# A change to a kernel

A Trainium2 kernel in Tile. Each change is traced through the code before it is run; then its result is given, and at the end why.

## The inputs

The reference program's inputs, by name, type and shape:

~~~text
x: float32 [4, 512, 512]
ctx_1024: float32 [4, 512, 256]
L0_attn_Wqkv_w: float32 [4096, 512]
L0_attn_Wqkv_b: float32 [4096]
L0_attn_lambda_q1: float32 [128]
L0_attn_lambda_k1: float32 [128]
L0_attn_lambda_q2: float32 [128]
L0_attn_lambda_k2: float32 [128]
L0_attn_subln_w: float32 [256]
L0_attn_out_w: float32 [512, 2048]
L0_attn_out_b: float32 [512]
L0_xattn_in_proj_w: float32 [512, 256]
L0_xattn_conv_w: float32 [512, 1, 4]
L0_xattn_conv_b: float32 [512]
L0_xattn_x_proj_w: float32 [48, 512]
L0_xattn_dt_proj_w: float32 [512, 16]
L0_xattn_dt_proj_b: float32 [512]
L0_xattn_A_log: float32 [512, 16]
L0_xattn_D: float32 [512]
L0_ffn_sw1: float32 [256, 512]
L0_ffn_swg: float32 [256, 512]
L0_ffn_sw2: float32 [512, 256]
L0_ffn_rw1: float32 [16, 256, 128]
L0_ffn_rwg: float32 [16, 256, 128]
L0_ffn_rw2: float32 [16, 128, 256]
L0_ffn_Wg: float32 [16, 512]
L0_ffn_Wdown: float32 [128, 512]
L0_ffn_Wup: float32 [512, 128]
L0_ffn_biases: float32 [16]
~~~

## The kernel

This version passes the check below.

~~~python
import math
from contextlib import ExitStack
import concourse.bass as bass
import concourse.tile as tile
from concourse import mybir
from concourse.masks import make_causal_mask, make_identity
from concourse._compat import with_exitstack
F32 = mybir.dt.float32
AF = mybir.ActivationFunctionType
ALU = mybir.AluOpType
AX = mybir.AxisListType
PSUM = bass.MemoryType.PSUM
DRAM = bass.MemoryType.DRAM
P = 128
B, S, HID = 4, 512, 512
NT = S // P
NH, NG, HD = 8, 4, 128
LAMBDA_INIT = 0.8 - 0.6 * math.exp(-0.3 * 1)
EPS = 1e-5
CTX, DI, NST, DTR, KC = 256, 512, 16, 16, 4
ND = DI // P
LAT, FH, NE, SCALE = 128, 256, 16, 2.5
NEG = -1e30
AHEAD = 1200
PER_UNIT, PER_EXPERT = 54 / 160, 19 / 37
def hurried(tc, steps, ahead):
    while True:
        with tc.high_priority(offset=ahead):
            try:
                next(steps)
            except StopIteration:
                return
        yield
def beside(main, side, per_main):
    owed = 0.0
    for _ in main:
        owed += per_main
        while owed >= 1:
            next(side, None)
            owed -= 1
@with_exitstack
def decoder_kernel(
    ctx: ExitStack,
    tc: tile.TileContext,
    x, xT, ctxT,
    wqkvT, bqkv, bv, lam4, subln, owT, ob,
    inT, convw, convb, xpT, dtT, dtb, alog, dskip,
    sw1T, swgT, sw2T, rw1T, rwgT, rw2T, wgT, wdT, wuT, gbias,
    out,
):
    nc = tc.nc
    const = ctx.enter_context(tc.tile_pool(name="const", bufs=1))
    small = ctx.enter_context(tc.tile_pool(name="small", bufs=4))
    dram = ctx.enter_context(tc.tile_pool(name="scratch", bufs=1, space=DRAM))
    sp = ctx.enter_context(tc.tile_pool(name="scan", bufs=1))
    wk_ = ctx.enter_context(tc.tile_pool(name="work", bufs=2))
    wp = ctx.enter_context(tc.tile_pool(name="weights", bufs=1))
    ps_s = ctx.enter_context(tc.tile_pool(name="ps_s", bufs=3, space=PSUM))
    ps_t = ctx.enter_context(tc.tile_pool(name="ps_t", bufs=1, space=PSUM))
    ps_o = ctx.enter_context(tc.tile_pool(name="ps_o", bufs=1, space=PSUM))
    ps_m = ctx.enter_context(tc.tile_pool(name="ps_m", bufs=2, space=PSUM))
    ps_x = ctx.enter_context(tc.tile_pool(name="ps_x", bufs=1, space=PSUM))
    def load(pool, shape, src, tag, name=None, bufs=None):
        t = pool.tile(shape, F32, tag=tag, name=name or tag, bufs=bufs)
        nc.sync.dma_start(out=t, in_=src)
        return t
    ident = const.tile([P, P], F32, tag="ident", name="ident")
    make_identity(nc, ident)
    mhalf = const.tile([P, NT], F32, tag="mhalf", name="mhalf")
    nc.gpsimd.memset(mhalf, -0.5)
    one = const.tile([P, 1], F32, tag="one", name="one")
    nc.gpsimd.memset(one, 1.0)
    res = [const.tile([P, NT, HID], F32, tag=f"res{b}", name=f"res{b}") for b in range(B)]
    bc_d = [dram.tile([2, NST, S], F32, tag=f"bc{b}", name=f"bc_d{b}") for b in range(B)]
    y_d = [dram.tile([P, ND, S], F32, tag=f"y{b}", name=f"y_d{b}") for b in range(B)]
    w_dr = [dram.tile([NE, S], F32, tag=f"w{b}", name=f"w_dr{b}") for b in range(B)]
    das = [const.tile([P, 2, S], F32, tag=f"da{k}", name=f"da{k}") for k in range(3)]
    for t in das:
        nc.gpsimd.memset(t[:, 1, 0:1], 0.0)
    def layernorm(src, dst):
        st = small.tile([P, NT, 6], F32, tag="ln_st", name="ln_st")
        mv = small.tile([P, NT, 2], F32, tag="ln_mv", name="ln_mv")
        ve = small.tile([P, NT], F32, tag="ln_ve", name="ln_ve")
        rs = small.tile([P, NT], F32, tag="ln_rs", name="ln_rs")
        nb = small.tile([P, NT], F32, tag="ln_nb", name="ln_nb")
        for i in range(NT):
            nc.vector.bn_stats(out=st[:, i, :], in_=src[:, i, :])
            nc.vector.bn_aggr(out=mv[:, i, :], in_=st[:, i, :])
        nc.vector.tensor_scalar(ve, mv[:, :, 1], EPS, None, ALU.add)
        nc.gpsimd.tensor_tensor(rs, ve, mhalf, ALU.pow)
        nc.vector.scalar_tensor_tensor(nb, mv[:, :, 0], -1.0, rs, ALU.mult, ALU.mult)
        for i in range(NT):
            nc.scalar.activation(
                dst[:, i, :], src[:, i, :], AF.Identity, bias=nb[:, i : i + 1], scale=rs[:, i : i + 1]
            )
    def load_qkv(g):
        q = slice(g * 512, (g + 1) * 512)
        k = slice(2048 + g * 256, 2048 + (g + 1) * 256)
        v = slice(3072 + g * 256, 3072 + (g + 1) * 256)
        wk = load(wp, [P, 4, 256], wqkvT[:, k].rearrange("(c p) n -> p c n", p=P), "wk")
        wv = load(wp, [P, 4, 256], wqkvT[:, v].rearrange("(c p) n -> p c n", p=P), "wv")
        wq = load(wp, [P, 4, 512], wqkvT[:, q].rearrange("(c p) n -> p c n", p=P), "wq")
        return wq, wk, wv
    def load_ow(g):
        return load(wp, [P, 4, HID], owT[g * 512 : (g + 1) * 512, :].rearrange("(c p) n -> p c n", p=P), "ow")
    def load_xT(b):
        return load(wk_, [P, 4, S], xT[b].rearrange("(c p) t -> p c t", p=P), "t8", "xT", bufs=1)
    xT0 = load_xT(0)
    w0 = load_qkv(0)
    bq = load(const, [P, 32], bqkv, "bq")
    w_in = load(const, [P, 2, DI], inT.rearrange("(c p) n -> p c n", p=P), "w_in")
    cw = load(const, [P, ND, KC], convw, "cw")
    cb = load(const, [P, ND], convb, "cb")
    cT0 = load(sp, [P, 2, S], ctxT[0].rearrange("(c p) t -> p c t", p=P), "pair", "cT", bufs=2)
    bvb = load(const, [P, NG * 256], bv.partition_broadcast(P), "bvb")
    w_xp = load(const, [P, ND, 48], xpT.rearrange("(c p) n -> p c n", p=P), "w_xp")
    w_dt = load(const, [DTR, DI], dtT, "w_dt")
    db = load(const, [P, ND], dtb, "db")
    dsk = load(const, [P, ND], dskip, "dsk")
    a_neg = load(const, [P, ND, NST], alog, "a_neg")
    nc.scalar.activation(a_neg, a_neg, AF.Exp)
    nc.vector.tensor_scalar(a_neg, a_neg, -1.0, None, ALU.mult)
    sub = load(const, [P, 2], subln, "sub")
    nc.vector.tensor_scalar(sub, sub, 1.0 - LAMBDA_INIT, None, ALU.mult)
    lt = load(sp, [P, 4 * HD], lam4.partition_broadcast(P), "xm", "lt", bufs=2)
    lt = lt.rearrange("p (a c d) -> p a c d", a=2, c=2)
    lp = sp.tile([P, 2, HD], F32, tag="xm", name="lp", bufs=2)
    ls = const.tile([P, 2], F32, tag="ls", name="ls")
    nlam = const.tile([P, 1], F32, tag="nlam", name="nlam")
    nc.vector.tensor_tensor(lp, lt[:, :, 0, :], lt[:, :, 1, :], ALU.mult)
    nc.vector.tensor_reduce(ls, lp, AX.X, ALU.add)
    nc.scalar.activation(ls, ls, AF.Exp)
    nc.vector.tensor_tensor(nlam, ls[:, 1:2], ls[:, 0:1], ALU.subtract)
    nc.vector.tensor_scalar(nlam, nlam, -LAMBDA_INIT, None, ALU.add)
    mask = const.tile([P, S], F32, tag="mask", name="mask")
    nc.gpsimd.memset(mask[:, : S - P], 0.0)
    make_causal_mask(nc, mask[:, S - P :], NEG)
    obb = load(wk_, [P, HID], ob.partition_broadcast(P), "pT", "obb")
    for b in range(B):
        nc.sync.dma_start(out=res[b], in_=x[b].rearrange("(i p) d -> p i d", p=P))
        nc.gpsimd.tensor_tensor(res[b], res[b], obb.unsqueeze(1).to_broadcast([P, NT, HID]), ALU.add)
    qk_scale = HD ** -0.5
    def project_T(dst, w, n, xTb, col):
        ps = ps_m.tile([P, S], F32, tag="mm", name="ps_qk")
        for c in range(4):
            nc.tensor.matmul(
                ps, lhsT=w[:, c, n * P : (n + 1) * P], rhs=xTb[:, c, :], start=(c == 0), stop=(c == 3)
            )
        nc.scalar.activation(dst, ps, AF.Identity, bias=bq[:, col : col + 1])
    def attention():
        for g in range(NG):
            wq, wk, wv = w0 if g == 0 else load_qkv(g)
            ow = load_ow(g)
            for b in range(B):
                xTb = xT0 if g == 0 and b == 0 else load_xT(b)
                kT = wk_.tile([P, 2, S], F32, tag="kT", name="kT")
                for c in range(2):
                    project_T(kT[:, c, :], wk, c, xTb, 16 + g * 2 + c)
                v = wk_.tile([P, NT, 256], F32, tag="v", name="v")
                for i in range(NT):
                    ps = ps_m.tile([P, S], F32, tag="mm", name="ps_v")
                    for c in range(4):
                        nc.tensor.matmul(
                            ps[:, :256], lhsT=xTb[:, c, i * P : (i + 1) * P], rhs=wv[:, c, :],
                            start=(c == 0), stop=(c == 3),
                        )
                    nc.vector.tensor_tensor(
                        v[:, i, :], ps[:, :256], bvb[:, g * 256 : (g + 1) * 256], ALU.add
                    )
                yield
                qTs = []
                for hh in range(2):
                    qT = wk_.tile([P, 2, S], F32, tag="qT", name="qT")
                    for c in range(2):
                        project_T(qT[:, c, :], wq, hh * 2 + c, xTb, (g * 2 + hh) * 2 + c)
                    qTs.append(qT)
                oTs = []
                for hh in range(2):
                    qT = qTs[hh]
                    o = wk_.tile([P, NT, 256], F32, tag="o", name="o")
                    ms = small.tile([P, NT], F32, tag="ms", name="ms")
                    for i in range(NT):
                        w = (i + 1) * P
                        nm = small.tile([P, 2], F32, tag="nm", name="nm")
                        sm = small.tile([P, 2], F32, tag="sm", name="sm")
                        e = wk_.tile([P, 2, S], F32, tag="e", name="e")
                        for c in range(2):
                            s = ps_s.tile([P, S], F32, tag="s", name="s")
                            nc.tensor.matmul(
                                s[:, :w], lhsT=qT[:, c, i * P : w], rhs=kT[:, c, :w], start=True, stop=True
                            )
                            nc.vector.tensor_tensor_reduce(
                                out=e[:, c, :w], in0=s[:, :w], in1=mask[:, S - w :], scale=-qk_scale, scalar=3e38,
                                op0=ALU.add, op1=ALU.min, accum_out=nm[:, c : c + 1],
                            )
                            nc.scalar.activation(
                                e[:, c, :w], e[:, c, :w], AF.Exp, bias=nm[:, c : c + 1], scale=-1.0,
                                accum_out=sm[:, c : c + 1],
                            )
                        rl = small.tile([P, 2], F32, tag="rl", name="rl")
                        cf = small.tile([P, 1], F32, tag="cf", name="cf")
                        nc.vector.reciprocal(rl, sm)
                        nc.vector.scalar_tensor_tensor(
                            cf, sm[:, 0:1], nlam, rl[:, 1:2], ALU.mult, ALU.mult
                        )
                        nc.vector.scalar_tensor_tensor(
                            e[:, 0, :w], e[:, 1, :w], cf, e[:, 0, :w], ALU.mult, ALU.add
                        )
                        pt = ps_t.tile([P, S], F32, tag="tr", name="pt")
                        for j in range(i + 1):
                            nc.tensor.transpose(
                                pt[:, j * P : (j + 1) * P], e[:, 0, j * P : (j + 1) * P], ident
                            )
                        pT = wk_.tile([P, S], F32, tag="pT", name="pT")
                        nc.scalar.copy(pT[:, :w], pt[:, :w])
                        po = ps_o.tile([P, 256], F32, tag="po", name="po")
                        for j in range(i + 1):
                            nc.tensor.matmul(
                                po, lhsT=pT[:, j * P : (j + 1) * P], rhs=v[:, j, :],
                                start=(j == 0), stop=(j == i),
                            )
                        nc.scalar.activation(o[:, i, :], po, AF.Copy, scale=rl[:, 0:1])
                        sq = wk_.tile([P, 256], F32, tag="sq", name="sq", bufs=1)
                        nc.scalar.activation(sq, o[:, i, :], AF.Square, accum_out=ms[:, i : i + 1])
                        yield
                    rs = small.tile([P, NT], F32, tag="rs", name="rs")
                    nc.vector.tensor_scalar(ms, ms, 1.0 / 256, EPS, ALU.mult, ALU.add)
                    nc.gpsimd.tensor_tensor(rs, ms, mhalf, ALU.pow)
                    for i in range(NT):
                        nc.scalar.activation(o[:, i, :], o[:, i, :], AF.Copy, scale=rs[:, i : i + 1])
                    oT = wk_.tile([P, 2, S], F32, tag="oT", name="oT")
                    for c in range(2):
                        pt = ps_t.tile([P, S], F32, tag="tr", name="pt_o")
                        for i in range(NT):
                            nc.tensor.transpose(
                                pt[:, i * P : (i + 1) * P], o[:, i, c * P : (c + 1) * P], ident
                            )
                        nc.scalar.activation(oT[:, c, :], pt, AF.Copy, scale=sub[:, c : c + 1])
                    oTs.append(oT)
                for i in range(NT):
                    ps = ps_m.tile([P, HID], F32, tag="mm", name="ps_out")
                    for c in range(4):
                        nc.tensor.matmul(
                            ps, lhsT=oTs[c // 2][:, c % 2, i * P : (i + 1) * P], rhs=ow[:, c, :],
                            start=(c == 0), stop=(c == 3),
                        )
                    nc.vector.tensor_tensor(res[b][:, i, :], res[b][:, i, :], ps, ALU.add)
                if g == NG - 1:
                    layernorm(res[b], res[b])
                yield
    def scan():
        turn = 0
        for b in range(B):
            cT = cT0 if b == 0 else load(
                sp, [P, 2, S], ctxT[b].rearrange("(c p) t -> p c t", p=P), "pair", "cT", bufs=2
            )
            y = sp.tile([P, ND, S], F32, tag="y", name="y")
            dt = sp.tile([P, ND, S], F32, tag="dt", name="dt")
            du = sp.tile([P, ND, S], F32, tag="du", name="du")
            for d in range(ND):
                ps = ps_x.tile([P, S], F32, tag="x", name="ps_in")
                for c in range(2):
                    nc.tensor.matmul(
                        ps, lhsT=w_in[:, c, d * P : (d + 1) * P], rhs=cT[:, c, :], start=(c == 0), stop=(c == 1)
                    )
                xm = sp.tile([P, S + KC - 1], F32, tag="xm", name="xm", bufs=2)
                nc.gpsimd.memset(xm[:, : KC - 1], 0.0)
                nc.scalar.copy(xm[:, KC - 1 :], ps)
                cv = dt[:, d, :]
                nc.vector.tensor_scalar(
                    cv, xm[:, :S], cw[:, d, 0:1], cb[:, d : d + 1], ALU.mult, ALU.add
                )
                for k in range(1, KC):
                    nc.vector.scalar_tensor_tensor(
                        cv, xm[:, k : k + S], cw[:, d, k : k + 1], cv, ALU.mult, ALU.add
                    )
            yield
            nc.scalar.activation(du, dt, AF.Sigmoid)
            nc.gpsimd.tensor_tensor(y, dt, du, ALU.mult)
            ps = ps_x.tile([P, S], F32, tag="x", name="ps_x")
            for d in range(ND):
                nc.tensor.matmul(
                    ps[:48, :], lhsT=w_xp[:, d, :], rhs=y[:, d, :], start=(d == 0), stop=(d == ND - 1)
                )
            xd = sp.tile([48, S], F32, tag="xd", name="xd")
            nc.scalar.copy(xd, ps[:48, :])
            nc.sync.dma_start(out=bc_d[b].rearrange("t n l -> (t n) l"), in_=xd[DTR:48, :])
            yield
            low = []
            for d in range(ND):
                ps = ps_x.tile([P, S], F32, tag="x", name="ps_dt")
                nc.tensor.matmul(
                    ps, lhsT=w_dt[:, d * P : (d + 1) * P], rhs=xd[:DTR, :], start=True, stop=True
                )
                t = du[:, d, :]
                nc.scalar.activation(t, ps, AF.Abs, bias=db[:, d : d + 1])
                nc.vector.tensor_scalar(dt[:, d, :], ps, db[:, d : d + 1], 0.0, ALU.add, ALU.max)
                nc.scalar.activation(t, t, AF.Exp, scale=-1.0)
                if d % 2 == 0:
                    low.append(sp.tile([P, 2, S], F32, tag="h", name="lo", bufs=3))
                lo = low[-1][:, d % 2, :]
                nc.vector.tensor_scalar(lo, t, 1.0, -1.0, ALU.add, ALU.add)
                nc.vector.tensor_tensor(lo, t, lo, ALU.subtract)
            nc.scalar.activation(du, du, AF.Ln, bias=one)
            for d in range(ND):
                nc.gpsimd.tensor_tensor(du[:, d, :], du[:, d, :], low[d // 2][:, d % 2, :], ALU.add)
                nc.gpsimd.tensor_tensor(dt[:, d, :], dt[:, d, :], du[:, d, :], ALU.add)
                nc.gpsimd.tensor_tensor(du[:, d, :], dt[:, d, :], y[:, d, :], ALU.mult)
                nc.vector.tensor_scalar(y[:, d, :], y[:, d, :], dsk[:, d : d + 1], None, ALU.mult)
            for n in range(NST):
                bc = sp.tile([P, 2, S], F32, tag="pair", name="bc", bufs=2)
                nc.sync.dma_start(out=bc, in_=bc_d[b][:, n, :].partition_broadcast(P))
                for d in range(0, ND, 2):
                    h = sp.tile([P, 2, S], F32, tag="h", name="h", bufs=3)
                    nc.vector.tensor_tensor(
                        h, du[:, d : d + 2, :], bc[:, 0:1, :].to_broadcast([P, 2, S]), ALU.mult
                    )
                    da = das[turn % 3]
                    turn += 1
                    nc.scalar.activation(da[:, 0, :], dt[:, d, :], AF.Exp, scale=a_neg[:, d, n : n + 1])
                    nc.scalar.activation(
                        da[:, 1, 1:], dt[:, d + 1, 1:], AF.Exp, scale=a_neg[:, d + 1, n : n + 1]
                    )
                    hf = h.rearrange("p a t -> p (a t)")
                    nc.vector.tensor_tensor_scan(
                        hf, da.rearrange("p a t -> p (a t)"), hf, 0.0, ALU.mult, ALU.add
                    )
                    nc.vector.tensor_tensor(h, h, bc[:, 1:2, :].to_broadcast([P, 2, S]), ALU.mult)
                    nc.vector.tensor_tensor(y[:, d : d + 2, :], y[:, d : d + 2, :], h, ALU.add)
                yield
            nc.sync.dma_start(out=y_d[b], in_=y)
    def glu(pg, ph, dst):
        r = wk_.tile([P, S], F32, tag="e", name="relu")
        nc.scalar.activation(r, pg, AF.Relu)
        nc.scalar.activation(r, r, AF.Square)
        nc.vector.tensor_tensor(dst, r, ph, ALU.mult)
    def prologue(b):
        yb = load(wk_, [P, ND, S], y_d[b], "t8", "yb", bufs=1)
        for i in range(NT):
            sg = wk_.tile([P, HID], F32, tag="pT", name="sg")
            nc.scalar.activation(sg, res[b][:, i, :], AF.Sigmoid)
            nc.gpsimd.tensor_tensor(sg, sg, res[b][:, i, :], ALU.mult)
            nc.vector.tensor_tensor(yb[:, i, :], yb[:, i, :], sg, ALU.mult)
        for i in range(NT):
            pt = ps_t.tile([P, HID], F32, tag="tr", name="pt_y")
            for d in range(ND):
                nc.tensor.transpose(pt[:, d * P : (d + 1) * P], yb[:, d, i * P : (i + 1) * P], ident)
            nc.vector.tensor_tensor(res[b][:, i, :], res[b][:, i, :], pt, ALU.add)
        layernorm(res[b], res[b])
        x2T = wk_.tile([P, 4, S], F32, tag="t8", name="x2T", bufs=1)
        for c in range(4):
            pt = ps_t.tile([P, S], F32, tag="tr", name="pt_x")
            for i in range(NT):
                nc.tensor.transpose(pt[:, i * P : (i + 1) * P], res[b][:, i, c * P : (c + 1) * P], ident)
            nc.scalar.copy(x2T[:, c, :], pt)
        pl = ps_m.tile([P, S], F32, tag="mm", name="ps_gate")
        for i in range(NT):
            for c in range(4):
                nc.tensor.matmul(
                    pl[:, i * NE : (i + 1) * NE], lhsT=x2T[:, c, i * P : (i + 1) * P], rhs=w_g[:, c, :],
                    start=(c == 0), stop=(c == 3),
                )
        pr = small.tile([P, NT, NE], F32, tag="pr", name="pr")
        nc.scalar.activation(pr.rearrange("p i e -> p (i e)"), pl[:, : NT * NE], AF.Sigmoid)
        sc = small.tile([P, NT, NE], F32, tag="sc", name="sc")
        nc.vector.tensor_tensor(sc, pr, gb.unsqueeze(1).to_broadcast([P, NT, NE]), ALU.add)
        m8 = small.tile([P, NT, 8], F32, tag="m8", name="m8")
        rp = small.tile([P, NT, NE], F32, tag="rp", name="rp")
        for i in range(NT):
            nc.vector.max(out=m8[:, i, :], in_=sc[:, i, :])
            nc.vector.match_replace(
                out=rp[:, i, :], in_to_replace=m8[:, i, :], in_values=sc[:, i, :], imm_value=-3e38
            )
        nc.vector.tensor_tensor(rp, rp, sc, ALU.not_equal)
        nc.vector.tensor_tensor(pr, pr, rp, ALU.mult)
        sp_ = small.tile([P, NT], F32, tag="sp", name="sp")
        nc.vector.tensor_reduce(sp_, pr, AX.X, ALU.add)
        nc.vector.reciprocal(sp_, sp_)
        nc.vector.scalar_tensor_tensor(
            pr, pr, SCALE, sp_.unsqueeze(2).to_broadcast([P, NT, NE]), ALU.mult, ALU.mult
        )
        pt = ps_t.tile([P, S], F32, tag="tr", name="pt_w")
        for i in range(NT):
            nc.tensor.transpose(pt[:NE, i * P : (i + 1) * P], pr[:, i, :], ident)
        wT = wk_.tile([NE, S], F32, tag="sq", name="wT", bufs=1)
        nc.scalar.copy(wT, pt[:NE, :])
        nc.sync.dma_start(out=w_dr[b], in_=wT)
        ps = ps_m.tile([P, S], F32, tag="mm", name="ps_lat")
        for c in range(4):
            nc.tensor.matmul(ps, lhsT=w_d[:, c, :], rhs=x2T[:, c, :], start=(c == 0), stop=(c == 3))
        xl = wk_.tile([P, S], F32, tag="kT", name="xl")
        nc.scalar.copy(xl, ps)
        sh = wk_.tile([P, 2, S], F32, tag="v", name="sh")
        for k in range(2):
            pg = ps_s.tile([P, S], F32, tag="s", name="pg_s")
            for c in range(4):
                nc.tensor.matmul(
                    pg, lhsT=w_sg[:, c, k * P : (k + 1) * P], rhs=x2T[:, c, :], start=(c == 0), stop=(c == 3)
                )
            ph = ps_s.tile([P, S], F32, tag="s", name="ph_s")
            for c in range(4):
                nc.tensor.matmul(
                    ph, lhsT=w_s1[:, c, k * P : (k + 1) * P], rhs=x2T[:, c, :], start=(c == 0), stop=(c == 3)
                )
            glu(pg, ph, sh[:, k, :])
        return xl, sh
    sc_steps = scan()
    beside(hurried(tc, attention(), AHEAD), sc_steps, PER_UNIT)
    w_g = load(wp, [P, 4, NE], wgT.rearrange("(c p) n -> p c n", p=P), "w_g")
    gb = load(wp, [P, NE], gbias.partition_broadcast(P), "gb")
    w_d = load(wp, [P, 4, LAT], wdT.rearrange("(c p) n -> p c n", p=P), "w_d")
    w_sg = load(wp, [P, 4, FH], swgT.rearrange("(c p) n -> p c n", p=P), "wk", "w_sg")
    w_s1 = load(wp, [P, 4, FH], sw1T.rearrange("(c p) n -> p c n", p=P), "wv", "w_s1")
    w_s2 = load(wp, [P, 2, HID], sw2T.rearrange("(c p) n -> p c n", p=P), "wq", "w_s2")
    w_u = load(wp, [P, HID], wuT, "ow", "w_u")
    def feed():
        ahead = prologue(0)
        yield
        for b in range(B):
            xl, sh = ahead
            pa = ps_o.tile([P, S], F32, tag="po", name="pa")
            for e in range(NE):
                if e == NE // 4 and b + 1 < B:
                    ahead = prologue(b + 1)
                w_e = wp.tile([P, 3, FH], F32, tag="w_e", name="w_e", bufs=2)
                nc.sync.dma_start(out=w_e[:, 0, :], in_=rwgT[:, e, :])
                nc.sync.dma_start(out=w_e[:, 1, :], in_=rw1T[:, e, :])
                nc.sync.dma_start(out=w_e[:, 2, :].rearrange("p (k n) -> p k n", k=2), in_=rw2T[:, e, :, :])
                wb = wk_.tile([P, S], F32, tag="qT", name="wb")
                nc.sync.dma_start(out=wb, in_=w_dr[b][e, :].partition_broadcast(P))
                xw = wk_.tile([P, S], F32, tag="oT", name="xw")
                nc.gpsimd.tensor_tensor(xw, xl, wb, ALU.mult)
                for k in range(2):
                    pg = ps_s.tile([P, S], F32, tag="s", name="pg")
                    nc.tensor.matmul(pg, lhsT=w_e[:, 0, k * P : (k + 1) * P], rhs=xl, start=True, stop=True)
                    ph = ps_s.tile([P, S], F32, tag="s", name="ph")
                    nc.tensor.matmul(ph, lhsT=w_e[:, 1, k * P : (k + 1) * P], rhs=xw, start=True, stop=True)
                    ht = wk_.tile([P, S], F32, tag="o", name="ht")
                    glu(pg, ph, ht)
                    nc.tensor.matmul(
                        pa, lhsT=w_e[:, 2, k * LAT : (k + 1) * LAT], rhs=ht,
                        start=(e == 0 and k == 0), stop=(e == NE - 1 and k == 1),
                    )
                yield
            aT = wk_.tile([P, S], F32, tag="pT", name="aT")
            nc.scalar.copy(aT, pa)
            for i in range(NT):
                po = ps_m.tile([P, HID], F32, tag="mm", name="ps_y")
                for k in range(2):
                    nc.tensor.matmul(
                        po, lhsT=sh[:, k, i * P : (i + 1) * P], rhs=w_s2[:, k, :], start=(k == 0), stop=False
                    )
                nc.tensor.matmul(po, lhsT=aT[:, i * P : (i + 1) * P], rhs=w_u, start=False, stop=True)
                nc.vector.tensor_tensor(res[b][:, i, :], res[b][:, i, :], po, ALU.add)
            layernorm(res[b], res[b])
            nc.sync.dma_start(out=out[b].rearrange("(i p) d -> p i d", p=P), in_=res[b])
            yield
    beside(hurried(tc, feed(), AHEAD), sc_steps, PER_EXPERT)
def _layout(i):
    import numpy as np
    def cols(a, *shape):
        a = np.asarray(a).reshape(-1, P, *shape)
        return np.swapaxes(a, 0, 1)
    d = {
        "x": i["x"],
        "xT": np.swapaxes(i["x"], 1, 2),
        "ctxT": np.swapaxes(i["ctx_1024"], 1, 2),
        "wqkvT": i["L0_attn_Wqkv_w"].T,
        "bqkv": cols(i["L0_attn_Wqkv_b"]),
        "bv": i["L0_attn_Wqkv_b"][3072:],
        "lam4": np.concatenate([i[f"L0_attn_lambda_{n}"] for n in ("q1", "k1", "q2", "k2")]),
        "subln": cols(i["L0_attn_subln_w"]),
        "owT": i["L0_attn_out_w"].T,
        "ob": i["L0_attn_out_b"],
        "inT": i["L0_xattn_in_proj_w"].T,
        "convw": cols(i["L0_xattn_conv_w"], KC),
        "convb": cols(i["L0_xattn_conv_b"]),
        "xpT": i["L0_xattn_x_proj_w"].T,
        "dtT": i["L0_xattn_dt_proj_w"].T,
        "dtb": cols(i["L0_xattn_dt_proj_b"]),
        "alog": cols(i["L0_xattn_A_log"], NST),
        "dskip": cols(i["L0_xattn_D"]),
        "sw1T": i["L0_ffn_sw1"].T,
        "swgT": i["L0_ffn_swg"].T,
        "sw2T": i["L0_ffn_sw2"].T,
        "rw1T": i["L0_ffn_rw1"].transpose(2, 0, 1),
        "rwgT": i["L0_ffn_rwg"].transpose(2, 0, 1),
        "rw2T": i["L0_ffn_rw2"].reshape(NE, LAT, 2, P).transpose(3, 0, 2, 1),
        "wgT": i["L0_ffn_Wg"].T,
        "wdT": i["L0_ffn_Wdown"].T,
        "wuT": i["L0_ffn_Wup"].T,
        "gbias": i["L0_ffn_biases"],
    }
    return {k: np.ascontiguousarray(v) for k, v in d.items()}
def kernel(**inputs):
    import numpy as _np
    import concourse.bacc as _bacc
    from concourse.bass_utils import run_bass_kernel_spmd as _run
    nc = _bacc.Bacc("TRN2", target_bir_lowering=False, num_devices=1)
    arrays, args = {}, []
    for name, a in _layout({k: _np.asarray(v) for k, v in inputs.items()}).items():
        arrays[f"in_{name}_dram"] = a
        args.append(
            nc.dram_tensor(f"in_{name}_dram", a.shape, mybir.dt.from_np(a.dtype), kind="ExternalInput").ap()
        )
    args.append(nc.dram_tensor("out_0_dram", (B, S, HID), F32, kind="ExternalOutput").ap())
    with tile.TileContext(nc) as tc:
        decoder_kernel(tc, *args)
    r = _run(nc, [arrays], core_ids=[0])
    return r.results[0]["out_0_dram"]
~~~

## The check

Each version is built for the chip and then run in the instruction-level simulator with its race detector on. The run must end, and the outputs must be finite and agree with the reference within bounds. A version can fail by a data race, a semaphore race, a deadlock, NaN or inf, wrong values, a read of memory that it has not written, or a refusal by the build. The simulator fills memory that was never written with NaN and refuses most reads of bytes that still belong to an earlier tile. Tile gives a tile its slot at its first write; tiles of one tag take their slots in the order in which the code first writes them, while other ready work may be reordered; a deadlock over slots is found when the kernel is built. The race detector takes semaphore waits and drains, with what follows from them, as order. Queue order serves between TensorE's matmuls and transposes, except in the row-tile case below; on another engine it does not order a compute instruction's write after an earlier compute instruction's read, whatever the distance. It also counts as data races, when nothing orders them, two engines on one PSUM bank and 32-partition quadrant, reads included; two matmuls from different row tiles of one tiling mode into one bank and quadrant; and two Pool instructions in which different Q7 cores both read or both write the same 16 partitions, the cores being counted from each operand's start partition. A wait on an engine's compute instruction covers its earlier compute instructions. Most reads of SBUF or PSUM bytes last written under another tensor's name are refused, padding included.

## Change 1, to the kernel above

~~~diff
--- before.py
+++ after.py
@@ -21,20 +21,21 @@
 ND = DI // P
 LAT, FH, NE, SCALE = 128, 256, 16, 2.5
 NEG = -1e30
-AHEAD = 1200
-PER_UNIT, PER_EXPERT = 54 / 160, 19 / 37
+AHEAD = 600
+STEPS = 1 + 8 * (NG * B - 1) + 2
+SHARE = (54 / STEPS, 19 / 38)
 def hurried(tc, steps, ahead):
     while True:
         with tc.high_priority(offset=ahead):
             try:
-                next(steps)
+                k = next(steps)
             except StopIteration:
                 return
-        yield
-def beside(main, side, per_main):
+        yield k
+def beside(main, side, share):
     owed = 0.0
-    for _ in main:
-        owed += per_main
+    for k in main:
+        owed += share[k]
         while owed >= 1:
             next(side, None)
             owed -= 1
@@ -56,10 +57,9 @@
     wk_ = ctx.enter_context(tc.tile_pool(name="work", bufs=2))
     wp = ctx.enter_context(tc.tile_pool(name="weights", bufs=1))
     ps_s = ctx.enter_context(tc.tile_pool(name="ps_s", bufs=3, space=PSUM))
-    ps_t = ctx.enter_context(tc.tile_pool(name="ps_t", bufs=1, space=PSUM))
-    ps_o = ctx.enter_context(tc.tile_pool(name="ps_o", bufs=1, space=PSUM))
+    ps_t = ctx.enter_context(tc.tile_pool(name="ps_t", bufs=2, space=PSUM))
+    ps_o = ctx.enter_context(tc.tile_pool(name="ps_o", bufs=2, space=PSUM))
     ps_m = ctx.enter_context(tc.tile_pool(name="ps_m", bufs=2, space=PSUM))
-    ps_x = ctx.enter_context(tc.tile_pool(name="ps_x", bufs=1, space=PSUM))
     def load(pool, shape, src, tag, name=None, bufs=None):
         t = pool.tile(shape, F32, tag=tag, name=name or tag, bufs=bufs)
         nc.sync.dma_start(out=t, in_=src)
@@ -74,7 +74,7 @@
     bc_d = [dram.tile([2, NST, S], F32, tag=f"bc{b}", name=f"bc_d{b}") for b in range(B)]
     y_d = [dram.tile([P, ND, S], F32, tag=f"y{b}", name=f"y_d{b}") for b in range(B)]
     w_dr = [dram.tile([NE, S], F32, tag=f"w{b}", name=f"w_dr{b}") for b in range(B)]
-    das = [const.tile([P, 2, S], F32, tag=f"da{k}", name=f"da{k}") for k in range(3)]
+    das = [const.tile([P, 2, S], F32, tag=f"da{k}", name=f"da{k}") for k in range(2)]
     for t in das:
         nc.gpsimd.memset(t[:, 1, 0:1], 0.0)
     def layernorm(src, dst):
@@ -93,26 +93,28 @@
             nc.scalar.activation(
                 dst[:, i, :], src[:, i, :], AF.Identity, bias=nb[:, i : i + 1], scale=rs[:, i : i + 1]
             )
-    def load_qkv(g):
-        q = slice(g * 512, (g + 1) * 512)
+    def load_kv(g):
         k = slice(2048 + g * 256, 2048 + (g + 1) * 256)
         v = slice(3072 + g * 256, 3072 + (g + 1) * 256)
         wk = load(wp, [P, 4, 256], wqkvT[:, k].rearrange("(c p) n -> p c n", p=P), "wk")
         wv = load(wp, [P, 4, 256], wqkvT[:, v].rearrange("(c p) n -> p c n", p=P), "wv")
-        wq = load(wp, [P, 4, 512], wqkvT[:, q].rearrange("(c p) n -> p c n", p=P), "wq")
-        return wq, wk, wv
+        bvb = load(wp, [P, 256], bv[g * 256 : (g + 1) * 256].partition_broadcast(P), "bvb")
+        return wk, wv, bvb
+    def load_q(g):
+        q = slice(g * 512, (g + 1) * 512)
+        return load(wp, [P, 4, 512], wqkvT[:, q].rearrange("(c p) n -> p c n", p=P), "wq")
     def load_ow(g):
         return load(wp, [P, 4, HID], owT[g * 512 : (g + 1) * 512, :].rearrange("(c p) n -> p c n", p=P), "ow")
     def load_xT(b):
         return load(wk_, [P, 4, S], xT[b].rearrange("(c p) t -> p c t", p=P), "t8", "xT", bufs=1)
     xT0 = load_xT(0)
-    w0 = load_qkv(0)
+    kv0 = load_kv(0)
+    wq0 = load_q(0)
     bq = load(const, [P, 32], bqkv, "bq")
     w_in = load(const, [P, 2, DI], inT.rearrange("(c p) n -> p c n", p=P), "w_in")
     cw = load(const, [P, ND, KC], convw, "cw")
     cb = load(const, [P, ND], convb, "cb")
     cT0 = load(sp, [P, 2, S], ctxT[0].rearrange("(c p) t -> p c t", p=P), "pair", "cT", bufs=2)
-    bvb = load(const, [P, NG * 256], bv.partition_broadcast(P), "bvb")
     w_xp = load(const, [P, ND, 48], xpT.rearrange("(c p) n -> p c n", p=P), "w_xp")
     w_dt = load(const, [DTR, DI], dtT, "w_dt")
     db = load(const, [P, ND], dtb, "db")
@@ -147,106 +149,161 @@
                 ps, lhsT=w[:, c, n * P : (n + 1) * P], rhs=xTb[:, c, :], start=(c == 0), stop=(c == 3)
             )
         nc.scalar.activation(dst, ps, AF.Identity, bias=bq[:, col : col + 1])
+    class Unit:
+        def __init__(self, u):
+            self.g, self.b = u // B, u % B
+    def project_k(u, c):
+        if c == 0:
+            u.kT = wk_.tile([P, 2, S], F32, tag="kT", name="kT")
+        project_T(u.kT[:, c, :], u.wk, c, u.xT, 16 + u.g * 2 + c)
+    def project_v(u, half):
+        if half == 0:
+            u.v = wk_.tile([P, NT, 256], F32, tag="v", name="v")
+        for i in (2 * half, 2 * half + 1):
+            ps = ps_m.tile([P, S], F32, tag="mm", name="ps_v")
+            for c in range(4):
+                nc.tensor.matmul(
+                    ps[:, :256], lhsT=u.xT[:, c, i * P : (i + 1) * P], rhs=u.wv[:, c, :],
+                    start=(c == 0), stop=(c == 3),
+                )
+            nc.vector.tensor_tensor(u.v[:, i, :], ps[:, :256], u.bvb, ALU.add)
+    def project_q(u, hh, c):
+        if c == 0:
+            u.qT[hh] = wk_.tile([P, 2, S], F32, tag="qT", name="qT")
+        project_T(u.qT[hh][:, c, :], u.wq, hh * 2 + c, u.xT, (u.g * 2 + hh) * 2 + c)
+    def softmax(u, hh, i):
+        w = (i + 1) * P
+        if i == 0:
+            u.l1[hh] = small.tile([P, NT], F32, tag="l1", name="l1")
+        nm = small.tile([P, 2], F32, tag="nm", name="nm")
+        l2 = small.tile([P, 1], F32, tag="l2", name="l2")
+        e = wk_.tile([P, 2, S], F32, tag="e", name="e", bufs=3)
+        sums = (u.l1[hh][:, i : i + 1], l2)
+        for c in range(2):
+            s = ps_s.tile([P, S], F32, tag="s", name="s")
+            nc.tensor.matmul(
+                s[:, :w], lhsT=u.qT[hh][:, c, i * P : w], rhs=u.kT[:, c, :w], start=True, stop=True
+            )
+            nc.vector.tensor_tensor_reduce(
+                out=e[:, c, :w], in0=s[:, :w], in1=mask[:, S - w :], scale=-qk_scale, scalar=3e38,
+                op0=ALU.add, op1=ALU.min, accum_out=nm[:, c : c + 1],
+            )
+            nc.scalar.activation(
+                e[:, c, :w], e[:, c, :w], AF.Exp, bias=nm[:, c : c + 1], scale=-1.0, accum_out=sums[c]
+            )
+        cf = small.tile([P, 1], F32, tag="cf", name="cf")
+        nc.vector.reciprocal(l2, l2)
+        nc.vector.scalar_tensor_tensor(cf, sums[0], nlam, l2, ALU.mult, ALU.mult)
+        nc.vector.scalar_tensor_tensor(e[:, 0, :w], e[:, 1, :w], cf, e[:, 0, :w], ALU.mult, ALU.add)
+        return u, hh, i, e
+    def values(u, hh, i, e):
+        w = (i + 1) * P
+        if i == 0:
+            u.o[hh] = wk_.tile([P, NT, 256], F32, tag="o", name="o")
+            u.ms[hh] = small.tile([P, NT], F32, tag="ms", name="ms")
+        pt = ps_t.tile([P, S], F32, tag="tr", name="pt")
+        for j in range(i + 1):
+            nc.tensor.transpose(pt[:, j * P : (j + 1) * P], e[:, 0, j * P : (j + 1) * P], ident)
+        pT = wk_.tile([P, S], F32, tag="pT", name="pT")
+        nc.scalar.copy(pT[:, :w], pt[:, :w])
+        po = ps_o.tile([P, 256], F32, tag="po", name="po")
+        for j in range(i + 1):
+            nc.tensor.matmul(
+                po, lhsT=pT[:, j * P : (j + 1) * P], rhs=u.v[:, j, :], start=(j == 0), stop=(j == i)
+            )
+        nc.scalar.copy(u.o[hh][:, i, :], po)
+        sq = wk_.tile([P, 256], F32, tag="sq", name="sq", bufs=1)
+        nc.scalar.activation(sq, po, AF.Square, accum_out=u.ms[hh][:, i : i + 1])
+        if i == NT - 1:
+            l1, ms = u.l1[hh], u.ms[hh]
+            rs = small.tile([P, NT], F32, tag="rs", name="rs")
+            nc.vector.scalar_tensor_tensor(rs, l1, EPS, l1, ALU.mult, ALU.mult)
+            nc.vector.scalar_tensor_tensor(ms, ms, 1.0 / 256, rs, ALU.mult, ALU.add)
+            nc.gpsimd.tensor_tensor(rs, ms, mhalf, ALU.pow)
+            for k in range(NT):
+                nc.scalar.activation(u.o[hh][:, k, :], u.o[hh][:, k, :], AF.Copy, scale=rs[:, k : k + 1])
+    def turn_o(u, hh):
+        oT = wk_.tile([P, 2, S], F32, tag="oT", name="oT")
+        for c in range(2):
+            pt = ps_t.tile([P, S], F32, tag="tr", name="pt_o")
+            for i in range(NT):
+                nc.tensor.transpose(
+                    pt[:, i * P : (i + 1) * P], u.o[hh][:, i, c * P : (c + 1) * P], ident
+                )
+            nc.scalar.activation(oT[:, c, :], pt, AF.Copy, scale=sub[:, c : c + 1])
+        u.oT[hh] = oT
+    def project_out(u, i):
+        ps = ps_m.tile([P, HID], F32, tag="mm", name="ps_out")
+        for c in range(4):
+            nc.tensor.matmul(
+                ps, lhsT=u.oT[c // 2][:, c % 2, i * P : (i + 1) * P], rhs=u.ow[:, c, :],
+                start=(c == 0), stop=(c == 3),
+            )
+        nc.vector.tensor_tensor(res[u.b][:, i, :], res[u.b][:, i, :], ps, ALU.add)
+        if i == NT - 1 and u.g == NG - 1:
+            layernorm(res[u.b], res[u.b])
     def attention():
-        for g in range(NG):
-            wq, wk, wv = w0 if g == 0 else load_qkv(g)
-            ow = load_ow(g)
-            for b in range(B):
-                xTb = xT0 if g == 0 and b == 0 else load_xT(b)
-                kT = wk_.tile([P, 2, S], F32, tag="kT", name="kT")
-                for c in range(2):
-                    project_T(kT[:, c, :], wk, c, xTb, 16 + g * 2 + c)
-                v = wk_.tile([P, NT, 256], F32, tag="v", name="v")
-                for i in range(NT):
-                    ps = ps_m.tile([P, S], F32, tag="mm", name="ps_v")
-                    for c in range(4):
-                        nc.tensor.matmul(
-                            ps[:, :256], lhsT=xTb[:, c, i * P : (i + 1) * P], rhs=wv[:, c, :],
-                            start=(c == 0), stop=(c == 3),
-                        )
-                    nc.vector.tensor_tensor(
-                        v[:, i, :], ps[:, :256], bvb[:, g * 256 : (g + 1) * 256], ALU.add
-                    )
-                yield
-                qTs = []
-                for hh in range(2):
-                    qT = wk_.tile([P, 2, S], F32, tag="qT", name="qT")
-                    for c in range(2):
-                        project_T(qT[:, c, :], wq, hh * 2 + c, xTb, (g * 2 + hh) * 2 + c)
-                    qTs.append(qT)
-                oTs = []
-                for hh in range(2):
-                    qT = qTs[hh]
-                    o = wk_.tile([P, NT, 256], F32, tag="o", name="o")
-                    ms = small.tile([P, NT], F32, tag="ms", name="ms")
-                    for i in range(NT):
-                        w = (i + 1) * P
-                        nm = small.tile([P, 2], F32, tag="nm", name="nm")
-                        sm = small.tile([P, 2], F32, tag="sm", name="sm")
-                        e = wk_.tile([P, 2, S], F32, tag="e", name="e")
-                        for c in range(2):
-                            s = ps_s.tile([P, S], F32, tag="s", name="s")
-                            nc.tensor.matmul(
-                                s[:, :w], lhsT=qT[:, c, i * P : w], rhs=kT[:, c, :w], start=True, stop=True
-                            )
-                            nc.vector.tensor_tensor_reduce(
-                                out=e[:, c, :w], in0=s[:, :w], in1=mask[:, S - w :], scale=-qk_scale, scalar=3e38,
-                                op0=ALU.add, op1=ALU.min, accum_out=nm[:, c : c + 1],
-                            )
-                            nc.scalar.activation(
-                                e[:, c, :w], e[:, c, :w], AF.Exp, bias=nm[:, c : c + 1], scale=-1.0,
-                                accum_out=sm[:, c : c + 1],
-                            )
-                        rl = small.tile([P, 2], F32, tag="rl", name="rl")
-                        cf = small.tile([P, 1], F32, tag="cf", name="cf")
-                        nc.vector.reciprocal(rl, sm)
-                        nc.vector.scalar_tensor_tensor(
-                            cf, sm[:, 0:1], nlam, rl[:, 1:2], ALU.mult, ALU.mult
-                        )
-                        nc.vector.scalar_tensor_tensor(
-                            e[:, 0, :w], e[:, 1, :w], cf, e[:, 0, :w], ALU.mult, ALU.add
-                        )
-                        pt = ps_t.tile([P, S], F32, tag="tr", name="pt")
-                        for j in range(i + 1):
-                            nc.tensor.transpose(
-                                pt[:, j * P : (j + 1) * P], e[:, 0, j * P : (j + 1) * P], ident
-                            )
-                        pT = wk_.tile([P, S], F32, tag="pT", name="pT")
-                        nc.scalar.copy(pT[:, :w], pt[:, :w])
-                        po = ps_o.tile([P, 256], F32, tag="po", name="po")
-                        for j in range(i + 1):
-                            nc.tensor.matmul(
-                                po, lhsT=pT[:, j * P : (j + 1) * P], rhs=v[:, j, :],
-                                start=(j == 0), stop=(j == i),
-                            )
-                        nc.scalar.activation(o[:, i, :], po, AF.Copy, scale=rl[:, 0:1])
-                        sq = wk_.tile([P, 256], F32, tag="sq", name="sq", bufs=1)
-                        nc.scalar.activation(sq, o[:, i, :], AF.Square, accum_out=ms[:, i : i + 1])
-                        yield
-                    rs = small.tile([P, NT], F32, tag="rs", name="rs")
-                    nc.vector.tensor_scalar(ms, ms, 1.0 / 256, EPS, ALU.mult, ALU.add)
-                    nc.gpsimd.tensor_tensor(rs, ms, mhalf, ALU.pow)
-                    for i in range(NT):
-                        nc.scalar.activation(o[:, i, :], o[:, i, :], AF.Copy, scale=rs[:, i : i + 1])
-                    oT = wk_.tile([P, 2, S], F32, tag="oT", name="oT")
-                    for c in range(2):
-                        pt = ps_t.tile([P, S], F32, tag="tr", name="pt_o")
-                        for i in range(NT):
-                            nc.tensor.transpose(
-                                pt[:, i * P : (i + 1) * P], o[:, i, c * P : (c + 1) * P], ident
-                            )
-                        nc.scalar.activation(oT[:, c, :], pt, AF.Copy, scale=sub[:, c : c + 1])
-                    oTs.append(oT)
-                for i in range(NT):
-                    ps = ps_m.tile([P, HID], F32, tag="mm", name="ps_out")
-                    for c in range(4):
-                        nc.tensor.matmul(
-                            ps, lhsT=oTs[c // 2][:, c % 2, i * P : (i + 1) * P], rhs=ow[:, c, :],
-                            start=(c == 0), stop=(c == 3),
-                        )
-                    nc.vector.tensor_tensor(res[b][:, i, :], res[b][:, i, :], ps, ALU.add)
-                if g == NG - 1:
-                    layernorm(res[b], res[b])
+        NU = NG * B
+        def begin(n):
+            u = Unit(n)
+            u.qT, u.o, u.ms, u.l1, u.oT = {}, {}, {}, {}, {}
+            u.xT = xT0 if n == 0 else load_xT(u.b)
+            if u.b == 0:
+                u.wk, u.wv, u.bvb = kv0 if n == 0 else load_kv(u.g)
+            else:
+                p = units[n - 1]
+                u.wk, u.wv, u.bvb = p.wk, p.wv, p.bvb
+            return u
+        def weights_q(n):
+            u = units[n]
+            u.wq = (wq0 if n == 0 else load_q(u.g)) if u.b == 0 else units[n - 1].wq
+        units = {0: begin(0)}
+        u = units[0]
+        project_k(u, 0)
+        project_k(u, 1)
+        weights_q(0)
+        project_q(u, 0, 0)
+        project_q(u, 0, 1)
+        project_v(u, 0)
+        project_v(u, 1)
+        yield
+        waiting = []
+        for n in range(NU + 1):
+            u = units.get(n)
+            p = units.get(n - 1)
+            q = None
+            for t in range(8):
+                hh, i = divmod(t, NT)
+                if u is not None:
+                    waiting.append(softmax(u, hh, i))
+                    if t == 0:
+                        project_q(u, 1, 0)
+                        project_q(u, 1, 1)
+                    if n + 1 < NU:
+                        if t == 1:
+                            q = units[n + 1] = begin(n + 1)
+                        elif t in (2, 3):
+                            project_k(q, t - 2)
+                        elif t in (4, 5):
+                            project_v(q, t - 4)
+                        elif t in (6, 7):
+                            if t == 6:
+                                weights_q(n + 1)
+                            project_q(q, 0, t - 6)
+                while waiting and (len(waiting) > 2 or u is None):
+                    values(*waiting.pop(0))
+                    if u is None:
+                        break
+                if t == 3 and p is not None:
+                    turn_o(p, 1)
+                    p.ow = load_ow(p.g) if p.b == 0 else units[n - 2].ow
+                if t in (4, 5, 6) and p is not None:
+                    for i in {4: (0,), 5: (1,), 6: (2, 3)}[t]:
+                        project_out(p, i)
+                if t == 7 and u is not None:
+                    turn_o(u, 0)
+                if u is None and t > 6:
+                    break
                 yield
     def scan():
         turn = 0
@@ -258,7 +315,7 @@
             dt = sp.tile([P, ND, S], F32, tag="dt", name="dt")
             du = sp.tile([P, ND, S], F32, tag="du", name="du")
             for d in range(ND):
-                ps = ps_x.tile([P, S], F32, tag="x", name="ps_in")
+                ps = ps_m.tile([P, S], F32, tag="mm", name="ps_in")
                 for c in range(2):
                     nc.tensor.matmul(
                         ps, lhsT=w_in[:, c, d * P : (d + 1) * P], rhs=cT[:, c, :], start=(c == 0), stop=(c == 1)
@@ -277,7 +334,7 @@
             yield
             nc.scalar.activation(du, dt, AF.Sigmoid)
             nc.gpsimd.tensor_tensor(y, dt, du, ALU.mult)
-            ps = ps_x.tile([P, S], F32, tag="x", name="ps_x")
+            ps = ps_m.tile([P, S], F32, tag="mm", name="ps_x")
             for d in range(ND):
                 nc.tensor.matmul(
                     ps[:48, :], lhsT=w_xp[:, d, :], rhs=y[:, d, :], start=(d == 0), stop=(d == ND - 1)
@@ -288,7 +345,7 @@
             yield
             low = []
             for d in range(ND):
-                ps = ps_x.tile([P, S], F32, tag="x", name="ps_dt")
+                ps = ps_m.tile([P, S], F32, tag="mm", name="ps_dt")
                 nc.tensor.matmul(
                     ps, lhsT=w_dt[:, d * P : (d + 1) * P], rhs=xd[:DTR, :], start=True, stop=True
                 )
@@ -315,7 +372,7 @@
                     nc.vector.tensor_tensor(
                         h, du[:, d : d + 2, :], bc[:, 0:1, :].to_broadcast([P, 2, S]), ALU.mult
                     )
-                    da = das[turn % 3]
+                    da = das[turn % 2]
                     turn += 1
                     nc.scalar.activation(da[:, 0, :], dt[:, d, :], AF.Exp, scale=a_neg[:, d, n : n + 1])
                     nc.scalar.activation(
@@ -330,11 +387,11 @@
                 yield
             nc.sync.dma_start(out=y_d[b], in_=y)
     def glu(pg, ph, dst):
-        r = wk_.tile([P, S], F32, tag="e", name="relu")
+        r = wk_.tile([P, S], F32, tag="e", name="relu", bufs=3)
         nc.scalar.activation(r, pg, AF.Relu)
         nc.scalar.activation(r, r, AF.Square)
         nc.vector.tensor_tensor(dst, r, ph, ALU.mult)
-    def prologue(b):
+    def prologue(b, w_sg, w_s1):
         yb = load(wk_, [P, ND, S], y_d[b], "t8", "yb", bufs=1)
         for i in range(NT):
             sg = wk_.tile([P, HID], F32, tag="pT", name="sg")
@@ -382,7 +439,7 @@
         pt = ps_t.tile([P, S], F32, tag="tr", name="pt_w")
         for i in range(NT):
             nc.tensor.transpose(pt[:NE, i * P : (i + 1) * P], pr[:, i, :], ident)
-        wT = wk_.tile([NE, S], F32, tag="sq", name="wT", bufs=1)
+        wT = wk_.tile([NE, S], F32, tag="pT", name="wT")
         nc.scalar.copy(wT, pt[:NE, :])
         nc.sync.dma_start(out=w_dr[b], in_=wT)
         ps = ps_m.tile([P, S], F32, tag="mm", name="ps_lat")
@@ -404,25 +461,27 @@
                 )
             glu(pg, ph, sh[:, k, :])
         return xl, sh
-    sc_steps = scan()
-    beside(hurried(tc, attention(), AHEAD), sc_steps, PER_UNIT)
     w_g = load(wp, [P, 4, NE], wgT.rearrange("(c p) n -> p c n", p=P), "w_g")
     gb = load(wp, [P, NE], gbias.partition_broadcast(P), "gb")
     w_d = load(wp, [P, 4, LAT], wdT.rearrange("(c p) n -> p c n", p=P), "w_d")
-    w_sg = load(wp, [P, 4, FH], swgT.rearrange("(c p) n -> p c n", p=P), "wk", "w_sg")
-    w_s1 = load(wp, [P, 4, FH], sw1T.rearrange("(c p) n -> p c n", p=P), "wv", "w_s1")
-    w_s2 = load(wp, [P, 2, HID], sw2T.rearrange("(c p) n -> p c n", p=P), "wq", "w_s2")
-    w_u = load(wp, [P, HID], wuT, "ow", "w_u")
+    def shared_weights():
+        w_sg = load(wp, [P, 4, FH], swgT.rearrange("(c p) n -> p c n", p=P), "wk", "w_sg")
+        w_s1 = load(wp, [P, 4, FH], sw1T.rearrange("(c p) n -> p c n", p=P), "wv", "w_s1")
+        w_s2 = wp.tile([P, 3, HID], F32, tag="wq", name="w_s2")
+        nc.sync.dma_start(out=w_s2[:, :2, :], in_=sw2T.rearrange("(c p) n -> p c n", p=P))
+        nc.sync.dma_start(out=w_s2[:, 2, :], in_=wuT)
+        return w_sg, w_s1, w_s2
     def feed():
-        ahead = prologue(0)
-        yield
+        w_sg, w_s1, w_s2 = shared_weights()
+        ahead = prologue(0, w_sg, w_s1)
+        yield 1
         for b in range(B):
             xl, sh = ahead
-            pa = ps_o.tile([P, S], F32, tag="po", name="pa")
+            pa = ps_t.tile([P, S], F32, tag="tr", name="pa")
             for e in range(NE):
                 if e == NE // 4 and b + 1 < B:
-                    ahead = prologue(b + 1)
-                w_e = wp.tile([P, 3, FH], F32, tag="w_e", name="w_e", bufs=2)
+                    ahead = prologue(b + 1, w_sg, w_s1)
+                w_e = wp.tile([P, 3, FH], F32, tag="w_e", name="w_e", bufs=3)
                 nc.sync.dma_start(out=w_e[:, 0, :], in_=rwgT[:, e, :])
                 nc.sync.dma_start(out=w_e[:, 1, :], in_=rw1T[:, e, :])
                 nc.sync.dma_start(out=w_e[:, 2, :].rearrange("p (k n) -> p k n", k=2), in_=rw2T[:, e, :, :])
@@ -441,7 +500,7 @@
                         pa, lhsT=w_e[:, 2, k * LAT : (k + 1) * LAT], rhs=ht,
                         start=(e == 0 and k == 0), stop=(e == NE - 1 and k == 1),
                     )
-                yield
+                yield 1
             aT = wk_.tile([P, S], F32, tag="pT", name="aT")
             nc.scalar.copy(aT, pa)
             for i in range(NT):
@@ -450,12 +509,20 @@
                     nc.tensor.matmul(
                         po, lhsT=sh[:, k, i * P : (i + 1) * P], rhs=w_s2[:, k, :], start=(k == 0), stop=False
                     )
-                nc.tensor.matmul(po, lhsT=aT[:, i * P : (i + 1) * P], rhs=w_u, start=False, stop=True)
+                nc.tensor.matmul(po, lhsT=aT[:, i * P : (i + 1) * P], rhs=w_s2[:, 2, :], start=False, stop=True)
                 nc.vector.tensor_tensor(res[b][:, i, :], res[b][:, i, :], po, ALU.add)
             layernorm(res[b], res[b])
             nc.sync.dma_start(out=out[b].rearrange("(i p) d -> p i d", p=P), in_=res[b])
-            yield
-    beside(hurried(tc, feed(), AHEAD), sc_steps, PER_EXPERT)
+            yield 1
+    def work():
+        att, ffn = attention(), feed()
+        for _ in range(STEPS):
+            next(att)
+            yield 0
+        for k in ffn:
+            yield k
+            next(att, None)
+    beside(hurried(tc, work(), AHEAD), scan(), SHARE)
 def _layout(i):
     import numpy as np
     def cols(a, *shape):
~~~

### Trace

1. The hunks, in order.
 - Constants and drivers: `AHEAD = 600`, `STEPS = 1 + 8 * (NG * B - 1) + 2`, `SHARE`. `hurried` and `beside` now pass an index `k`.
 - PSUM pools: `ps_t` bufs 2, `ps_o` bufs 2, `ps_x` gone.
 - `das` goes from 3 tiles to 2.
 - Loads: `load_kv` and `load_q` are split, and `bvb` is per group in `wp`.
 - Attention is rewritten as `softmax`, `values`, `turn_o`, `project_out`, pipelined over units. Tags are kT, v, qT, e (3), o, oT, pT, sq, tr, po, mm.
 - Scan: its PSUM tiles move to tag `mm`, and it uses `turn % 2`.
 - FFN: `relu` has bufs=3, `wT` moves to tag pT, the up weight is row 2 of `w_s2` in tag wq, `pa` moves to `ps_t` tag `tr`, and `w_e` has bufs=3.
 - `work()` interleaves the tail of attention with `feed()`.

2. PSUM banks. `ps_s` 3, `ps_t` 2, `ps_o` 2 and `ps_m` 2 give 9 tiles. Each is padded to one bank, and a partition has 8. Is a pool missed? Before the change: 3 + 1 + 1 + 2 + 1 = 8. After it, `ps_x` is removed (-1), while `ps_t` and `ps_o` gain one each (+2), so the sum is 9. The Trainium skill's PSUM page gives 8 banks of 2 KiB per partition. `po` is [P, 256] F32, 1 KiB, but PSUM is padded to one bank. Five tags are in use: s 3, tr 2, po 2, mm 2. The total of 9 is against 8 banks, or 18 KiB against 16 KiB. Step 3 checks the retained text of each pool line.

3. The pool lines as they stand afterwards are:
 - `tc.tile_pool(name="ps_s", bufs=3, space=PSUM)`, an unchanged context line;
 - `ps_t` with `bufs=2`;
 - `ps_o` with `bufs=2`;
 - `ps_m` with `bufs=2`, also unchanged.

 All are entered through `ctx` at the kernel's start and live to its end. Tag `s` is used by `softmax`, `prologue` and `feed` without a `bufs` override. Tag `tr` is used by `values`, `turn_o`, `prologue` and `pa`. Tag `po` is used only by `values`, with `pa` moved off it. Tag `mm` serves the projections and the scan. None passes a smaller `bufs`, so 3 + 2 + 2 + 2 = 9 stands. The build cannot place nine one-bank buffers in eight banks.

4. Does the scan's y reach DRAM in time? `STEPS` = 1 + 120 + 2 = 123, and 123 × 54/123 is about 54 scan calls before the feed. One batch has 2 + 16 = 18 yields, and its y is written on calls 19, 37, 55 and 73. `prologue(2)` follows 1 + 17 + 4 = 22 feed yields, which adds 11 calls for 65, above 55. `prologue(3)` follows 39 feed yields, adding 19 for 73, with half a call left over to absorb rounding. The order closes here.

5. Attention pipeline. At n = 0, t = 0 `waiting` holds 1. At t = 2 it reaches 3 and unit 0's first entry is popped. In a middle unit, `values(p, 1, 3)` comes at t = 1 of the next n, before `turn_o(p, 1)` at t = 3. `values(u, 0, 3)` comes at t = 5, before `turn_o(u, 0)` at t = 7. At n = 16, t = 0 and t = 1 drain the last two. `units[n - 2].ow` at n = 16 is unit 14's, set at n = 15, t = 3. These indices close.

6. Normalisation. The old code scales o by 1/l1. The new one keeps o' = o·l1, and `rs` becomes (mean(o'²) + EPS·l1²)^-0.5. The product o'·rs equals o·(mean(o²) + EPS)^-0.5, so the values agree. `scalar_tensor_tensor(rs, l1, EPS, l1, ...)` is written before `ms` reads it.

7. `das` with two tiles: the zero at `[:, 1, 0:1]` is set on both, and the Exp writes `1:` only. The scan reads `da` before the next write, and Tile tracks that dependency. It closes.

8. The handover in `work()`. After 123 calls attention stands after n = 15, t = 1. `prologue(0)` is written, then t = 2, then expert 0, then t = 3. Could expert 0 hold slots that t = 3 needs? Tag `o` has 2 slots. `o(14,1)` is read by `turn_o(14, 1)` at t = 3, and `o(15,0)` is first written at t = 2 and read until t = 7. So `ht` of expert 0 needs the slot of `o(14,1)`, freed only by the transposes of t = 3. Those write `pt_o` in tag `tr`.

9. `pa` is also in tag `tr`, and its first write is expert 0's `nc.tensor.matmul(pa, ..., rhs=ht, ...)`, earlier in the code than `pt_o`. Tiles of one tag are first written in code order. So `ht` waits on `turn_o(14, 1)`, whose `pt_o` waits on `pa`, whose first write reads `ht`. That is a closed cycle on every schedule.

10. Tag qT repeats it. `qT(15,0)` and `qT(15,1)` fill both slots, so `wb` of expert 0 waits for the softmax of t = 3. Its `s` tiles come after expert 0's `pg` and `ph` in tag `s`, and `ph` reads `xw`, which reads `wb`. In tag `e`, the tile of t = 1, `e(t1)`, is freed only through a `pt` that is ordered after `pa`.

11. Steps 2 and 8 compete, so the bank count needs a second look. `ps_s` 3 + `ps_t` 2 = 5, + `ps_o` 2 = 7, + `ps_m` 2 = 9. The count is unchanged. The remaining question is which the build meets first. Slots and their cycle are worked out in scheduling, on leaving the TileContext. A pool's reservation does not depend on which instructions can be ordered, yet the printed lines do not show when pool space is checked. Pools overlapping for the whole kernel cannot share banks.

12. Forecast. The nine banks are certain on every schedule and need no instruction to be ordered. The cycle of steps 8 and 9 is equally certain but presupposes that the slots exist. The space refusal ranks first, with the slot deadlock as the alternative. The values, the scan order and the unit indices hold.

Verdict before the run: the build refuses it (chance of passing: 2 in 100).

### Result

The version was refused by the build.

~~~text
ValueError: Not enough space for pool "ps_m" with 4 kb per partition, max_allocated=0 in MemoryType.PSUM. There was 1 banks left
  Pool allocated at kernel.py:62
  line 575, in kernel: decoder_kernel(tc, *args)
~~~

## Trying a fix

Step 2 found it: `ps_s` 3, `ps_t` 2 and `ps_o` 2 leave 1 bank, and `ps_m` needs 2, its 4 kb. `ps_o` returns one; `pa` needs `ps_t` at two. Steps 8 to 10's handover cycle also needs mending: `STEPS` moves eight steps, past the last softmax and `values`.

~~~diff
--- before.py
+++ after.py
@@ -23,5 +23,5 @@
 NEG = -1e30
 AHEAD = 600
-STEPS = 1 + 8 * (NG * B - 1) + 2
+STEPS = 1 + 8 * NG * B + 2
 SHARE = (54 / STEPS, 19 / 38)
 def hurried(tc, steps, ahead):
@@ -59,5 +59,5 @@
     ps_s = ctx.enter_context(tc.tile_pool(name="ps_s", bufs=3, space=PSUM))
     ps_t = ctx.enter_context(tc.tile_pool(name="ps_t", bufs=2, space=PSUM))
-    ps_o = ctx.enter_context(tc.tile_pool(name="ps_o", bufs=2, space=PSUM))
+    ps_o = ctx.enter_context(tc.tile_pool(name="ps_o", bufs=1, space=PSUM))
     ps_m = ctx.enter_context(tc.tile_pool(name="ps_m", bufs=2, space=PSUM))
     def load(pool, shape, src, tag, name=None, bufs=None):
~~~

Eight banks are then used. `STEPS` is 131 of 136 attention yields. At the handover one `o` slot is free for `ht`, and a second `tr` slot serves `turn_o` beside `pa`. Expert 1's `xw` waits for `project_out`, which needs nothing later. About 54 scan calls still precede the feed, so call 73 comes before `prologue(3)`. SBUF counts to about 206.6 KiB, under 208 but close; a hidden slot or space fault is the main risk. Chance of passing: 86 in 100.

The patched version passed the check.

The run confirms that the two edits together pass; it was not on a chip. The patch cures the bank shortage. The `STEPS` hunk was not tested alone, so the handover cycle rests on the trace. Given up are the second `po` buffer and the overlap of unit 15's later softmax steps with the feed; its `turn_o` and `project_out` still interleave. `ps_s` at two buffers would also free a bank.

## Why change 1 failed

The Trainium skill's PSUM page gives 8 banks per partition, and every tile takes at least one whole bank, so pools open together must fit in eight. Before the change they filled exactly eight; dropping `ps_x` saved one bank, but widening `ps_t` and `ps_o` cost two. Pools reserve in code order, so the last one opened, `ps_m`, is the one refused.

On a chip. The build refuses this version, so no program exists and nothing reaches a chip.

The trace in hindsight. The forecast was right, by the true cause. Step 2 has one false phrase, "Five tags are in use"; its own list names four, `s`, `tr`, `po` and `mm`, and the total is unaffected. Step 1's tag list for attention is incomplete: it leaves out, among others, `s`, `t8` and the tags of `small`; step 3 brings `s` in. Step 11 left open when pool space is checked; the message settles it, since it comes from within the call `decoder_kernel(tc, *args)`, before the TileContext is left and scheduling is done. The second fault, the slot cycle of steps 8 to 10, was never reached by a run. The patched version does not have it: with `STEPS` at 131 the feed starts after the last `values`, when one `o` slot is free for `ht` and no attention tile of tag `qT` or `e` is still in use.

To carry over. When a change moves or widens PSUM pools, add up `bufs` over every tag of every open pool, count each tile as at least one bank, and compare with 8. A half-bank tile still costs a bank, unless two halves are made slices of one tile.
